# A change to a kernel

A Trainium2 kernel in Tile for eight cores. Each change is traced through the code before it is run; then its result is given, and at the end why.

## The reference

~~~python
import numpy as np
import jax
import jax.numpy as jnp
def _softmax(x, axis=-1):
    return jax.nn.softmax(x, axis=axis)
def _gelu(x):
    return jax.nn.gelu(x, approximate=True)
def _silu(x):
    return jax.nn.silu(x)
def _sigmoid(x):
    return jax.nn.sigmoid(x)
def _layernorm(x, axis=-1, eps=1e-05):
    m = jnp.mean(x, axis=axis, keepdims=True)
    v = jnp.var(x, axis=axis, keepdims=True)
    return (x - m) / jnp.sqrt(v + eps)
def _scatter_add(tgt, idx, src, axis=0):
    return tgt.at[idx].add(src)
def _segment_sum(src, seg, n):
    return jax.ops.segment_sum(src, seg, n)
kernel_name = 'mk_macaron_d1_jaxref_r4_28c420'
def setup_float32(seed: int=0):
    np.random.seed(seed)
    _w = jnp.asarray
    def _L0_attn_setup():
        import jax, jax.numpy as jnp
        import numpy as np
        EMB = 256
        HEADS = 16
        HEADSIZE = EMB // HEADS
        EPS = 1e-05
        def _layernorm(x, g, b):
            m = jnp.mean(x, axis=-1, keepdims=True)
            v = jnp.mean((x - m) ** 2, axis=-1, keepdims=True)
            return (x - m) * jax.lax.rsqrt(v + EPS) * g + b
        key = jax.random.key(0)
        ks = jax.random.split(key, 6)
        B, T = (4, 512)
        s = 1.0 / np.sqrt(EMB)
        return {'x': jax.random.normal(ks[0], (B, T, EMB), dtype=jnp.float32), 'Wk': jax.random.normal(ks[1], (EMB, EMB), dtype=jnp.float32) * s, 'Wq': jax.random.normal(ks[2], (EMB, EMB), dtype=jnp.float32) * s, 'Wv': jax.random.normal(ks[3], (EMB, EMB), dtype=jnp.float32) * s, 'Wo': jax.random.normal(ks[4], (EMB, EMB), dtype=jnp.float32) * s, 'bo': jnp.zeros((EMB,), dtype=jnp.float32), 'kln_g': jnp.ones((HEADSIZE,), dtype=jnp.float32), 'kln_b': jnp.zeros((HEADSIZE,), dtype=jnp.float32), 'qln_g': jnp.ones((HEADSIZE,), dtype=jnp.float32), 'qln_b': jnp.zeros((HEADSIZE,), dtype=jnp.float32)}
    _L0_attn_in = _L0_attn_setup()
    def _L0_ffn_setup():
        import jax, jax.numpy as jnp
        import numpy as np
        B, S, D = (8, 1024, 256)
        E, R, K = (6, 16, 2)
        key = jax.random.key(0)
        ks = jax.random.split(key, 9)
        sc = 0.02
        return {'x': jax.random.normal(ks[0], (B, S, D), jnp.float32), 'base_W': jax.random.normal(ks[1], (D, D), jnp.float32) * sc, 'base_b': jax.random.normal(ks[2], (D,), jnp.float32) * sc, 'shared_A': jax.random.normal(ks[3], (R, D), jnp.float32) * sc, 'shared_B': jax.random.normal(ks[4], (D, R), jnp.float32) * sc, 'routed_A': jax.random.normal(ks[5], (E, R, D), jnp.float32) * sc, 'routed_B': jax.random.normal(ks[6], (E, D, R), jnp.float32) * sc, 'router_W': jax.random.normal(ks[7], (E, D), jnp.float32) * sc, 'router_b': jax.random.normal(ks[8], (E,), jnp.float32) * sc}
    _L0_ffn_in = _L0_ffn_setup()
    _d = {'L0_attn_x': _L0_attn_in['x'], 'L0_attn_Wk': _L0_attn_in['Wk'], 'L0_attn_Wq': _L0_attn_in['Wq'], 'L0_attn_Wv': _L0_attn_in['Wv'], 'L0_attn_Wo': _L0_attn_in['Wo'], 'L0_attn_bo': _L0_attn_in['bo'], 'L0_attn_kln_g': _L0_attn_in['kln_g'], 'L0_attn_kln_b': _L0_attn_in['kln_b'], 'L0_attn_qln_g': _L0_attn_in['qln_g'], 'L0_attn_qln_b': _L0_attn_in['qln_b'], 'L0_ffn_base_W': _L0_ffn_in['base_W'], 'L0_ffn_base_b': _L0_ffn_in['base_b'], 'L0_ffn_shared_A': _L0_ffn_in['shared_A'], 'L0_ffn_shared_B': _L0_ffn_in['shared_B'], 'L0_ffn_routed_A': _L0_ffn_in['routed_A'], 'L0_ffn_routed_B': _L0_ffn_in['routed_B'], 'L0_ffn_router_W': _L0_ffn_in['router_W'], 'L0_ffn_router_b': _L0_ffn_in['router_b']}
    _x0 = _d['L0_attn_x']
    _d['L0_attn_x'] = jax.random.normal(jax.random.fold_in(jax.random.key(0), 1), (1, 4096, 256), dtype=_x0.dtype)
    del _x0
    return _d
def reference_float32(L0_attn_x, L0_attn_Wk, L0_attn_Wq, L0_attn_Wv, L0_attn_Wo, L0_attn_bo, L0_attn_kln_g, L0_attn_kln_b, L0_attn_qln_g, L0_attn_qln_b, L0_ffn_base_W, L0_ffn_base_b, L0_ffn_shared_A, L0_ffn_shared_B, L0_ffn_routed_A, L0_ffn_routed_B, L0_ffn_router_W, L0_ffn_router_b):
    def _L0_attn_ref(x, Wk, Wq, Wv, Wo, bo, kln_g, kln_b, qln_g, qln_b):
        import jax, jax.numpy as jnp
        import numpy as np
        EMB = 256
        HEADS = 16
        HEADSIZE = EMB // HEADS
        EPS = 1e-05
        def _layernorm(x, g, b):
            m = jnp.mean(x, axis=-1, keepdims=True)
            v = jnp.mean((x - m) ** 2, axis=-1, keepdims=True)
            return (x - m) * jax.lax.rsqrt(v + EPS) * g + b
        B, T, E = x.shape
        k = jnp.einsum('bte,fe->btf', x, Wk).reshape(B, T, HEADS, HEADSIZE)
        q = jnp.einsum('bte,fe->btf', x, Wq).reshape(B, T, HEADS, HEADSIZE)
        v = jnp.einsum('bte,fe->btf', x, Wv).reshape(B, T, HEADS, HEADSIZE)
        k = _layernorm(k, kln_g, kln_b)
        q = _layernorm(q, qln_g, qln_b)
        scale = E ** (-0.25)
        q = q * scale
        k = k * scale
        dot = jnp.einsum('bihd,bjhd->bhij', q, k)
        causal = jnp.triu(jnp.ones((T, T), dtype=bool), k=1)
        dot = jnp.where(causal, -jnp.inf, dot)
        att = jax.nn.softmax(dot, axis=-1)
        out = jnp.einsum('bhij,bjhd->bihd', att, v).reshape(B, T, E)
        return jnp.einsum('bte,fe->btf', out, Wo) + bo
    def _L0_ffn_ref(x, base_W, base_b, shared_A, shared_B, routed_A, routed_B, router_W, router_b):
        import jax, jax.numpy as jnp
        import numpy as np
        B, S, D = (8, 1024, 256)
        E, R, K = (6, 16, 2)
        base_out = jax.lax.stop_gradient(jnp.einsum('bsi,oi->bso', x, base_W) + base_b)
        shared_out = jnp.einsum('bsr,or->bso', jnp.einsum('bsi,ri->bsr', x, shared_A), shared_B)
        logits = jnp.einsum('bsi,ei->bse', x, router_W) + router_b
        gate = jax.nn.softmax(logits, axis=-1)
        topk_w, topk_i = jax.lax.top_k(gate, K)
        sparse_w = jnp.sum(jax.nn.one_hot(topk_i, E, dtype=gate.dtype) * topk_w[..., None], axis=-2)
        sparse_w = sparse_w / (jnp.sum(sparse_w, axis=-1, keepdims=True) + 1e-06)
        h = jnp.einsum('bsi,eri->bser', x, routed_A)
        routed_outs = jnp.einsum('bser,eor->bseo', h, routed_B)
        routed_out = jnp.einsum('bseo,bse->bso', routed_outs, sparse_w)
        return base_out + shared_out + routed_out
    x = L0_attn_x
    x = x + 0.5 * _L0_ffn_ref(_layernorm(x, axis=-1), L0_ffn_base_W, L0_ffn_base_b, L0_ffn_shared_A, L0_ffn_shared_B, L0_ffn_routed_A, L0_ffn_routed_B, L0_ffn_router_W, L0_ffn_router_b)
    x = x + _L0_attn_ref(_layernorm(x, axis=-1), L0_attn_Wk, L0_attn_Wq, L0_attn_Wv, L0_attn_Wo, L0_attn_bo, L0_attn_kln_g, L0_attn_kln_b, L0_attn_qln_g, L0_attn_qln_b)
    x = x + 0.5 * _L0_ffn_ref(_layernorm(x, axis=-1), L0_ffn_base_W, L0_ffn_base_b, L0_ffn_shared_A, L0_ffn_shared_B, L0_ffn_routed_A, L0_ffn_routed_B, L0_ffn_router_W, L0_ffn_router_b)
    return x
_drawn_inputs = setup_float32
def setup_float32(seed=0):
    import zlib
    import numpy as np
    out = dict(_drawn_inputs(seed))
    spreads = {'L0_attn_bo': (0.0, 0.1),
     'L0_attn_kln_g': (1.0, 0.6),
     'L0_attn_kln_b': (0.0, 2.0),
     'L0_attn_qln_g': (1.0, 0.6),
     'L0_attn_qln_b': (0.0, 2.0)}
    factors = {'L0_attn_Wk': 2.803,
     'L0_attn_Wq': 2.767,
     'L0_ffn_routed_A': 3.387,
     'L0_ffn_routed_B': 3.393,
     'L0_ffn_router_W': 4.249,
     'L0_ffn_router_b': 8.0}
    for name, (base, spread) in spreads.items():
        noise = np.random.default_rng([zlib.crc32(name.encode()), seed]).standard_normal(out[name].shape)
        drawn = base * np.exp(spread * noise) if base else spread * noise
        out[name] = jnp.asarray(drawn.astype(out[name].dtype))
    for name, factor in factors.items():
        out[name] = (out[name] * factor).astype(out[name].dtype)
    return out
def setup_inputs():
    return {k: jnp.asarray(v).astype(jnp.bfloat16) for k, v in setup_float32(0).items()}
def reference(**inputs):
    out = reference_float32(**{k: v.astype(jnp.float32) for k, v in inputs.items()})
    return jax.tree.map(lambda v: v.astype(jnp.bfloat16), out)
~~~

## The kernel

This version passes the check below. Parts that the changes do not touch are left out, as marked.

~~~python
import concourse.bass as bass
import concourse.tile as tile
from concourse import mybir
F32 = mybir.dt.float32
F16 = mybir.dt.float16
BF16 = mybir.dt.bfloat16
I32 = mybir.dt.int32
U32 = mybir.dt.uint32
ALU = mybir.AluOpType
ACTF = mybir.ActivationFunctionType
AX = mybir.AxisListType
GROUP = [list(range(8))]
# ... lines 13 to 16 left out
def kernel(tc, ins, outs):
# ... lines 18 to 25 left out
        tc.psum_pool(name="ps", bufs=1) as ps,
    ):
        MB = ps.tile([128, 512], F32, name="MB")
        ACC = ps.tile([128, 512], F32, name="ACC")
        def b16(bank):
            return bank.bitcast(BF16)
# ... lines 32 to 38 left out
        ball = cp.tile([128, 256], BF16, name="ball")
# ... lines 40 to 44 left out
        bob = cp.tile([128, 256], BF16, name="bob")
# ... lines 46 to 54 left out
        for t, nm in enumerate(("L0_attn_Wq", "L0_attn_Wk", "L0_attn_Wv")):
            nc.sync.dma_start(out=wqkv[:, t, :, :], in_=ins[nm].rearrange("(c p) i -> p c i", p=128))
        nc.sync.dma_start(out=ball[112:113, :], in_=ins["L0_ffn_base_b"][:].unsqueeze(0))
        for t, nm in enumerate(("L0_attn_qln_g", "L0_attn_qln_b", "L0_attn_kln_g", "L0_attn_kln_b")):
            nc.sync.dma_start(out=lnp[:, t, :], in_=ins[nm][:].partition_broadcast(128))
        for t, nm in enumerate(("L0_attn_qln_g", "L0_attn_qln_b", "L0_attn_kln_g", "L0_attn_kln_b")):
# ... lines 61 to 70 left out
        hw = [cp.tile([128, 2, 113], BF16, name=f"hw{i}") for i in range(2)] + \
# ... lines 72 to 77 left out
        ident = cp.tile([128, 128], BF16, name="ident")
        nc.gpsimd.memset(ident[:], 0.0)
        nc.gpsimd.affine_select(out=ident[:], in_=ident[:], pattern=[[-1, 128]], compare_op=ALU.not_equal,
                                fill=1.0, base=0, channel_multiplier=1)
        iota6 = cp.tile([128, 1, 6], F32, name="iota6")
# ... lines 83 to 86 left out
        nc.gpsimd.affine_select(out=perm[:], in_=perm[:], pattern=[[-16, 2], [-32, 4], [-1, 16]],
                                compare_op=ALU.not_equal, fill=1.0, base=0, channel_multiplier=1)
        cent = cp.tile([128, 2, 4, 16], BF16, name="cent")
        nc.gpsimd.memset(cent[:], -1.0 / 16)
        nc.gpsimd.affine_select(out=cent[:], in_=cent[:], pattern=[[-16, 2], [-32, 4], [0, 16]],
                                compare_op=ALU.is_ge, fill=0.0, base=0, channel_multiplier=1)
        nc.gpsimd.affine_select(out=cent[:], in_=cent[:], pattern=[[16, 2], [32, 4], [0, 16]],
                                compare_op=ALU.is_ge, fill=0.0, base=15, channel_multiplier=-1)
        nc.vector.tensor_tensor(cent[:], cent[:], perm[:], ALU.add)
        vones = cp.tile([128, 4, 4, 8], BF16, name="vones")
        nc.gpsimd.memset(vones[:], 1.0 / 16)
        nc.gpsimd.affine_select(out=vones[:], in_=vones[:], pattern=[[0, 4], [0, 4], [-16, 8]],
                                compare_op=ALU.is_ge, fill=0.0, base=0, channel_multiplier=1)
        nc.gpsimd.affine_select(out=vones[:], in_=vones[:], pattern=[[0, 4], [0, 4], [16, 8]],
                                compare_op=ALU.is_ge, fill=0.0, base=15, channel_multiplier=-1)
        for cmp_ in (1, -1):
            nc.gpsimd.affine_select(out=vones[:], in_=vones[:], pattern=[[cmp_, 4], [-cmp_, 4], [0, 8]],
                                    compare_op=ALU.is_ge, fill=0.0, base=0, channel_multiplier=0)
        sel = cp.tile([32, 4, 8, 16], BF16, name="sel")
        nc.gpsimd.memset(sel[:], 0.0)
        nc.gpsimd.affine_select(out=sel[:], in_=sel[:], pattern=[[-8, 4], [-1, 8], [0, 16]],
                                compare_op=ALU.not_equal, fill=1.0, base=0, channel_multiplier=1)
        tile16 = cp.tile([16, 8, 16], BF16, name="tile16")
        nc.gpsimd.memset(tile16[:], 0.0)
        nc.gpsimd.affine_select(out=tile16[:], in_=tile16[:], pattern=[[0, 8], [-1, 16]],
                                compare_op=ALU.not_equal, fill=1.0, base=0, channel_multiplier=1)
# ... lines 113 to 122 left out
        wrhs = cp.tile([128, 2, 374], BF16, name="wrhs")
# ... lines 124 to 135 left out
        class Norm:
            def __init__(self, dsts, srcs, use_act):
                self.d, self.s, self.act, self.T = dsts, srcs, use_act, len(srcs)
                T = self.T
                self.st = wp.tile([128, T, 6], F32, name=f"st{T}")
                self.mv = wp.tile([128, T, 2], F32, name=f"mv{T}")
                self.rs = wp.tile([128, T], F32, name=f"rs{T}")
            def stats(self):
# ... lines 144 to 147 left out
                if self.act:
                    nc.scalar.activation(self.rs[:], self.mv[:, :, 1], ACTF.Ln, bias=epsc[:])
                    nc.scalar.activation(self.rs[:], self.rs[:], ACTF.Exp, scale=-0.5)
                else:
                    nc.vector.tensor_scalar(self.rs[:], self.mv[:, :, 1], EPS, None, ALU.add)
                    nc.gpsimd.tensor_tensor(self.rs[:], self.rs[:], mhalf[:].to_broadcast([128, self.T]), ALU.pow)
            def apply(self):
                for t in range(self.T):
                    nc.vector.tensor_scalar(self.d[t], self.s[t], self.mv[:, t, 0:1], self.rs[:, t:t + 1],
                                            ALU.subtract, ALU.mult)
        class Gate:
            def __init__(self, i, pms, use_act):
                T = len(pms)
# ... lines 161 to 170 stand in the diff
                T, lg, mx, ix, ex = self.T, self.lg, self.mx, self.ix, self.ex
                for t in range(T):
                    nc.vector.tensor_tensor(lg[:, t, 0:6], self.pms[t][:, 112:118], rb[:], ALU.add)
                for t in range(T):
                    nc.vector.max(mx[:, t, :], lg[:, t, :])
                nc.vector.tensor_tensor(ex[:], lg[:, :, 0:6], mx[:, :, 0:1].to_broadcast([128, T, 6]), ALU.subtract)
                if self.act:
                    nc.scalar.activation(ex[:], ex[:], ACTF.Exp)
                else:
# ... lines 180 to 195 stand in the diff
                    nc.vector.scalar_tensor_tensor(
                        hw[self.i][:, t, 0:112].rearrange("p (e r) -> p e r", r=16),
                        self.pms[t][:, 0:112].rearrange("p (e r) -> p e r", r=16), zz[:, t, 2:3],
                        nm[:, t, :].unsqueeze(2).to_broadcast([128, 7, 16]), ALU.mult, ALU.mult)
        x1 = [cp.tile([128, 256], F32, name=f"x1_{g}") for g in range(4)]
# ... lines 201 to 208 stand in the diff
                self.xh2 = wp.tile([128, 2, 256], BF16, name="xhB")
# ... lines 210 to 237 stand in the diff
                                     start=False, stop=True, skip_group_check=True)
            def residual(self):
                for t in range(2):
                    g = 2 * self.pc + t
                    nc.vector.scalar_tensor_tensor(x1[g][:], self.pms[t][:, 0:256], 0.5, x_in[:, g, :],
                                                   ALU.mult, ALU.add)
# ... lines 244 to 254 stand in the diff
            for t in range(3):
                rhs = cent if t < 2 else perm
                for kc in range(2):
                    for ic in range(2):
                        nc.tensor.matmul(T[3 + t][:, 256 * ic + 128 * kc:256 * ic + 128 * kc + 128],
                                         wqkv[:, t, kc, 128 * ic:128 * ic + 128],
                                         rhs[:].rearrange("p h s d -> p (h s d)"), start=True, stop=True)
        def prep_qkv_copy():
            for t in range(3):
                for ic in range(2):
                    srcv = T[3 + t][:, 256 * ic:256 * ic + 256].rearrange("p (k h s) -> p h k s", k=2, h=2)
                    nc.scalar.copy(wqT[:, t, ic, :, :, :], srcv)
        def prep_gb():
            nc.tensor.matmul(MB[:, 0:4], tile16[:].rearrange("p s d -> p (s d)"), lncol[:], start=True, stop=True)
            nc.vector.tensor_scalar(gb[:], MB[:, 0:4], 0.25, None, ALU.mult)
# ... lines 270 to 284 left out
        def bound2():
            nc.vector.tensor_tensor(bs[:, 4:5], bs[:, 4:5], bs[:, 5:6], ALU.add)
            nc.vector.scalar_tensor_tensor(bs[:, 6:7], bs[:, 3:4], 4.0, bs[:, 4:5], ALU.mult, ALU.add)
            nc.vector.tensor_scalar(bs[:, 6:7], bs[:, 6:7], -0.25, None, ALU.mult)
            nc.vector.scalar_tensor_tensor(negu[:], bs[:, 0:1], -1.0 / 16, bs[:, 6:7], ALU.mult, ALU.add)
            nc.vector.tensor_scalar(flag[:], bs[0:1, 6:7], -32.0, None, ALU.is_lt)
        def fill(i):
            nc.vector.tensor_scalar(rqk[i][:, :, 0, :], rqk[i][:, :, 1, :], negu[0:64, :], None, ALU.mult)
        class Qkv:
            def __init__(self, pc, q, k, v, var, bcq, bck):
                self.pc, self.b, self.var, self.bc = pc, (q, k, v), var, (bcq, bck)
                self.rhs = [x2T[pc][:, ic, :, :].rearrange("p t k -> p (t k)") for ic in range(2)]
                self.sq = wp.tile([128, 2, 512], BF16, name="sq")
                self.lv = wp.tile([32, 256], F32, name="lv")
                self.rstd = wp.tile([32, 256], F16, name="rstd")
                self.qc = wp.tile([128, 2, 512], F32, name="qc")
            def mm(self, t):
                for h in range(2):
                    for ic in range(2):
                        nc.tensor.matmul(self.b[t][:, 256 * h:256 * h + 256],
                                         wqT[:, t, ic, h, :, :].rearrange("p k s -> p (k s)"), self.rhs[ic],
                                         start=(ic == 0), stop=(ic == 1))
            def sq_act(self, t):
                nc.scalar.activation(self.sq[:, t, :], self.b[t], ACTF.Square)
            def copy(self, t):
                nc.vector.tensor_copy(self.qc[:, t, :], self.b[t])
            def sq_dve(self, t):
# ... lines 312 to 322 stand in the diff
                for h in range(2):
                    nc.tensor.matmul(self.bc[t][:, 256 * h:256 * h + 256],
                                     sel[:, 2 * t + h, :, :].rearrange("p s d -> p (s d)"), self.rstd[:],
                                     start=True, stop=True)
            def scale(self, t):
                nc.vector.scalar_tensor_tensor(sqk[self.pc][:, :, t, :],
                                               self.qc[:, t, :].rearrange("p (h n) -> p h n", h=2),
                                               gb[:, 2 * t:2 * t + 1],
                                               self.bc[t].rearrange("p (h n) -> p h n", h=2), ALU.mult, ALU.mult)
            def shift(self, t, on_act):
                dst = sqk[self.pc][:, :, t, :]
                if on_act:
                    nc.scalar.activation(dst, dst, ACTF.Identity, bias=gb[:, 2 * t + 1:2 * t + 2])
                else:
                    nc.vector.tensor_scalar(dst, dst, gb[:, 2 * t + 1:2 * t + 2], None, ALU.add)
        def exchange_qkv(pc):
            with tc.collective(replica_groups=GROUP, shared_outs=[rqk[pc][:], rv[pc][:]], sems=2,
                               stream="main") as cc:
                s0, s1 = cc.sems
                n1 = cc.remote_dma_broadcast_einops(
                    rv[pc][:], sv[pc][:], remote_sem=s1, rearrange="R (S d) h n -> S (h d) R n", sizes={"S": 8})
                n0 = 0
                for h in range(2):
                    n0 += cc.remote_dma_broadcast_einops(
                        rqk[pc][32 * h:32 * h + 16, :, :, :].rearrange("d r t n -> d r (t n)"),
                        sqk[pc][:, h, :, :].rearrange("p t n -> p (t n)"),
                        remote_sem=s0, rearrange="R (S d) f -> S d R f", sizes={"S": 8})
                cc.wait_inc(s1, n1, acquire=[rv[pc][:]])
                cc.wait_inc(s0, n0, acquire=[rqk[pc][:]])
        def vprep(pc, bank):
            V = b16(bank)[:, 0:512].rearrange("p (j d) -> p j d", j=16)
            for j in range(16):
                g, r = j // 8, j % 8
                nc.tensor.transpose(V[:, j, :], rv[pc][:, r, 128 * g:128 * g + 128], ident[0:32, 0:32])
            nc.vector.tensor_copy(vaug[pc][:, :, :, 0:16], V.rearrange("p j (h d) -> p j h d", h=2))
        def true_max(pc):
            band = cp.tile([128, 15 * 128], BF16, name=f"band{pc}")
            nc.gpsimd.memset(band[:], 0.0)
            nc.gpsimd.affine_select(out=band[:], in_=band[:], pattern=[[-1, 15 * 128]], compare_op=ALU.is_ge,
                                    fill=-3.0e38, base=7 * 128, channel_multiplier=1)
# ... lines 363 to 366 left out
            for gi in range(2):
                g = 2 * pc + gi
                for h in range(2):
                    with tc.For_i(0, 8) as r:
# ... lines 371 to 388 left out
                        nc.vector.tensor_reduce(maxs[:, 2 * gi + h, bass.ds(r, 1)], mx8[:, 0:2 * g + 2],
                                                axis=AX.X, op=ALU.max)
# ... lines 391 to 394 left out
            ns = cp.tile([32, 128], BF16, name=f"ns{pc}")
# ... lines 396 to 398 left out
            for gi in range(2):
                for h in range(2):
                    j = 8 * (2 * gi + h)
                    nc.sync.dma_start(out=rqk[pc][32 * h + 16:32 * h + 17, :, 0, 128 * gi:128 * gi + 128],
                                      in_=nd[j:j + 8, :].unsqueeze(0))
        def guard(pc):
            with tc.If(unsafe == 1, preferred_fallthrough_block=False):
                true_max(pc)
            nc.sync.dma_start(out=rqk2[pc][64:128, :, :, :], in_=rqk[pc][:])
# ... lines 408 to 411 left out
                nc.gpsimd.tensor_copy(wop[:, fc, :, :, :], wo[:, fc, :].rearrange("p (r h d) -> p h r d", r=8, h=2))
        def prep_wo_pe(bank):
            for fc in range(2):
                for h in range(2):
                    nc.tensor.matmul(bank[:, 256 * h + 128 * fc:256 * h + 128 * fc + 128],
# ... lines 417 to 423 stand in the diff
            return src[p:p + 17, r0 + lo:r0 + lo + w, 0, 128 * (g % 2):128 * (g % 2) + 128]
        def kap(b, h, rep):
            g, r = b // 8, b % 8
            src, p = (rqk2[g // 2], 64 + 32 * h) if rep else (rqk[g // 2], 32 * h)
            return src[p:p + 17, r, 1, 128 * (g % 2):128 * (g % 2) + 128]
        def vap(b, h):
            g, r = b // 8, b % 8
            return vaug[g // 2][:, (g % 2) * 8 + r, h, :]
        chunks = []
        for m in range(8):
            d = 4 * m
            D = [[(m, h, d, 0, 4)] for h in range(2)]
# ... lines 436 to 448 stand in the diff
        done_count = {m: 0 for m in range(8)}
        started = set()
        def halves_of(lo, w):
            res = []
            for half in range(2):
                a, b = max(lo, 2 * half), min(lo + w, 2 * half + 2)
                if a < b:
                    res.append((half, a - 2 * half, a - lo, b - a))
            return res
        total = {m: sum(len(halves_of(lo, w)) for c in chunks for bank in c for (mm, h, b, lo, w) in bank if mm == m)
                 for m in range(8)}
        def do_s(n):
            S = S_[n % 2]
            widths = []
            used = {0: 0, 1: 0}
# ... lines 464 to 470 stand in the diff
                                     start=True, stop=True, tile_position=((64 if rep else 0) + 32 * h, 0))
                    o += 128 * w
# ... lines 473 to 502 stand in the diff
                    o += 128 * w
                    if done_count[m] == total[m]:
                        finish_m(m)
        def finish_m(m):
            g, half = m // 2, m % 2
# ... lines 508 to 527 stand in the diff
            if last:
                nc.scalar.activation(rl[:], ov[:, :, 1, :], ACTF.Ln)
                nc.scalar.activation(rl[:], rl[:], ACTF.Exp, scale=-1.0)
            else:
                nc.vector.reciprocal(rl[:], ov[:, :, 1, :])
            nc.vector.tensor_tensor(on[:], ov[:, :, 0, :], rl[:], ALU.mult)
            yield 1
            po = MB[:, 0:256]
            for h in range(2):
                nc.tensor.matmul(po, on[:, h, :], woT[:, h, :], start=(h == 0), stop=(h == 1))
            x2 = wp.tile([128, 256], F32, name="x2")
            nc.vector.tensor_tensor(x2[:], po, x1b[g][:], ALU.add)
            xh = wp.tile([128, 256], BF16, name="xh")
            nrm = Norm([xh[:]], [x2[:]], last)
# ... lines 542 to 576 stand in the diff
                item[0] -= 1
                while item[0] <= 0:
                    try:
                        item[0] = next(item[1])
# ... lines 581 to 588 stand in the diff
            fb.lora()
# ... lines 590 to 603 stand in the diff
                    q.sq_dve(t)
# ... lines 605 to 628 stand in the diff
                n1a.stats()
# ... lines 630 to 636 stand in the diff
                nc.scalar.copy(ball[0:112, :], T[5][0:112, 0:256])
                prep_qkv_pe()
                ga = fa.gate(True)
                ga.select()
                ga.weigh()
# ... lines 642 to 708 stand in the diff
                do_av(*a)
            while bg:
                pump()
~~~

## The check

Each version is built for the chip and then run in the instruction-level simulator with its race detector on. The run must end, and the outputs must be finite and agree with the reference within bounds. A version can fail by a data race, a semaphore race, a deadlock, NaN or inf, wrong values, a read of memory that it has not written, or a refusal by the build. The simulator fills memory that was never written with NaN and refuses most reads of bytes that still belong to an earlier tile. Tile gives a tile its slot at its first write; tiles of one tag take their slots in the order in which the code first writes them, while other ready work may be reordered; a deadlock over slots is found when the kernel is built.

## Change 1, to the kernel above

~~~diff
--- before.py
+++ after.py
@@ -161,10 +161,8 @@
                 self.i, self.pms, self.act, self.T, self.lg = i, pms, use_act, T, lgp[i]
                 self.mx = wp.tile([128, T, 8], F32, name=f"mx{T}")
                 self.ix = wp.tile([128, T, 8], U32, name=f"ix{T}")
-                self.fx = wp.tile([128, T, 2], F32, name=f"fx{T}")
                 self.ex = wp.tile([128, T, 6], F32, name=f"ex{T}")
-                self.oh = wp.tile([128, T, 6], F32, name=f"oh{T}")
-                self.oh2 = wp.tile([128, T, 6], F32, name=f"oh2{T}")
+                self.oh = wp.tile([128, T, 2, 6], F32, name=f"oh{T}")
                 self.nm = wp.tile([128, T, 7], F32, name=f"nm{T}")
                 self.zz = wp.tile([128, T, 3], F32, name=f"zz{T}")
             def select(self):
@@ -180,16 +178,14 @@
                     nc.gpsimd.tensor_tensor(ex[:], ebase[:].to_broadcast([128, T, 6]), ex[:], ALU.pow)
                 for t in range(T):
                     nc.vector.max_index(ix[:, t, :], mx[:, t, :], lg[:, t, :])
-                nc.vector.tensor_copy(self.fx[:], ix[:, :, 0:2])
-                iot = iota6[:].to_broadcast([128, T, 6])
-                nc.vector.tensor_tensor(self.oh[:], iot, self.fx[:, :, 0:1].to_broadcast([128, T, 6]), ALU.is_equal)
-                nc.vector.tensor_tensor(self.oh2[:], iot, self.fx[:, :, 1:2].to_broadcast([128, T, 6]), ALU.is_equal)
-                nc.vector.tensor_tensor(self.oh[:], self.oh[:], self.oh2[:], ALU.add)
+                nc.vector.tensor_tensor(self.oh[:], iota6[:].unsqueeze(1).to_broadcast([128, T, 2, 6]),
+                                        ix[:, :, 0:2].unsqueeze(3).to_broadcast([128, T, 2, 6]), ALU.is_equal)
             def weigh(self):
-                T, ex, nm, zz = self.T, self.ex, self.nm, self.zz
+                T, ex, nm, zz, oh = self.T, self.ex, self.nm, self.zz, self.oh
+                nc.vector.tensor_tensor(oh[:], oh[:], ex[:].unsqueeze(2).to_broadcast([128, T, 2, 6]), ALU.mult)
                 nc.vector.tensor_reduce(zz[:, :, 0:1], ex[:], axis=AX.X, op=ALU.add)
-                nc.vector.tensor_tensor(nm[:, :, 0:6], ex[:], self.oh[:], ALU.mult)
-                nc.vector.tensor_reduce(zz[:, :, 1:2], nm[:, :, 0:6], axis=AX.X, op=ALU.add)
+                nc.vector.tensor_reduce(zz[:, :, 1:2], oh[:], axis=AX.XY, op=ALU.add)
+                nc.vector.tensor_tensor(nm[:, :, 0:6], oh[:, :, 0, :], oh[:, :, 1, :], ALU.add)
                 nc.vector.scalar_tensor_tensor(nm[:, :, 6:7], zz[:, :, 0:1], 1e-6, zz[:, :, 1:2], ALU.mult, ALU.add)
                 nc.vector.reciprocal(zz[:, :, 2:3], nm[:, :, 6:7])
                 for t in range(T):
@@ -201,8 +197,8 @@
         x1b = [cp.tile([128, 256], F32, name=f"x1b_{g}") for g in range(4)]
         x2T = [cp.tile([128, 2, 2, 128], BF16, name=f"x2T_{i}") for i in range(2)]
         class Ffn1:
-            def __init__(self, pc, tr, tr2, pms):
-                self.pc, self.tr, self.tr2, self.pms = pc, tr, tr2, pms
+            def __init__(self, pc, trs, hcol, pms):
+                self.pc, self.trs, self.hT_ps, self.pms = pc, trs, hcol, pms
                 self.xh = wp.tile([128, 2, 256], BF16, name="xhA")
                 self.xhT = wp.tile([128, 2, 2, 128], BF16, name="xhT")
                 self.hT = wp.tile([128, 256], BF16, name="hT2")
@@ -210,28 +206,28 @@
             def norm1(self):
                 return Norm([self.xh[:, t, :] for t in range(2)], [x_in[:, 2 * self.pc + t, :] for t in range(2)],
                             True)
-            def _transpose(self, tr, xh, dst, split):
+            def _transpose(self, trs, xh, dst, engs):
                 for ic in range(2):
                     for t in range(2):
-                        nc.tensor.transpose(tr[:, 256 * ic + 128 * t:256 * ic + 128 * t + 128],
+                        nc.tensor.transpose(trs[ic][:, 128 * t:128 * t + 128],
                                             xh[:, t, 128 * ic:128 * ic + 128], ident[:])
-                if split:
-                    nc.scalar.copy(dst[:, 0, :, :], tr[:, 0:256].rearrange("p (t k) -> p t k", t=2))
-                    nc.vector.tensor_copy(dst[:, 1, :, :], tr[:, 256:512].rearrange("p (t k) -> p t k", t=2))
-            def tr_in(self, split):
-                self._transpose(self.tr, self.xh, self.xhT, split)
+                for ic in range(2):
+                    engs[ic](dst[:, ic, :, :], trs[ic].rearrange("p (t k) -> p t k", t=2))
+            def tr_in(self, *engs):
+                self._transpose(self.trs, self.xh, self.xhT, engs)
             def mm(self):
-                for t in range(2):
-                    for ic in range(2):
-                        nc.tensor.matmul(self.pms[t][:, 0:374], self.xhT[:, ic, t, :], wrhs[:, ic, :],
-                                         start=(ic == 0), stop=(ic == 1))
+                for lo, hi in ((256, 374), (0, 256)):
+                    for t in range(2):
+                        for ic in range(2):
+                            nc.tensor.matmul(self.pms[t][:, lo:hi], self.xhT[:, ic, t, :], wrhs[:, ic, lo:hi],
+                                             start=(ic == 0), stop=(ic == 1))
             def gate(self, use_act):
                 return Gate(self.pc, [pm[:, 256:374] for pm in self.pms], use_act)
             def tr_h(self):
                 for t in range(2):
-                    nc.tensor.transpose(self.tr2[0:113, 512 + 128 * t:640 + 128 * t], hw[self.pc][:, t, :], ident[:])
+                    nc.tensor.transpose(self.hT_ps[0:113, 128 * t:128 * t + 128], hw[self.pc][:, t, :], ident[:])
             def copy_h(self, eng):
-                eng(self.hT[0:113, :], self.tr2[0:113, 512:768])
+                eng(self.hT[0:113, :], self.hT_ps[0:113, :])
             def lora(self):
                 for t in range(2):
                     nc.tensor.matmul(self.pms[t][:, 0:256], self.hT[0:113, 128 * t:128 * t + 128], ball[0:113, :],
@@ -244,11 +240,8 @@
             def norm2(self, use_act):
                 return Norm([self.xh2[:, t, :] for t in range(2)], [x1[2 * self.pc + t][:] for t in range(2)],
                             use_act)
-            def tr_out(self, tr, split):
-                self._transpose(tr, self.xh2, x2T[self.pc], split)
-            def add_bo(self):
-                for t in range(2):
-                    nc.gpsimd.tensor_tensor(x1b[2 * self.pc + t][:], x1[2 * self.pc + t][:], bob[:], ALU.add)
+            def tr_out(self, trs, *engs):
+                self._transpose(trs, self.xh2, x2T[self.pc], engs)
         wqT = cp.tile([128, 3, 2, 2, 2, 64], BF16, name="wqT")
         gb = cp.tile([128, 4], F32, name="gb")
         def prep_qkv_pe():
@@ -312,11 +305,12 @@
                 nc.vector.tensor_tensor(self.sq[:, t, :], self.qc[:, t, :], self.qc[:, t, :], ALU.mult)
             def copy_v(self, eng):
                 eng(sv[self.pc][:], self.b[2].rearrange("p (h n) -> p h n", h=2))
+            def sum_sq(self, t):
+                for j in (2 * t, 2 * t + 1):
+                    nc.tensor.matmul(self.var[0:32, 0:256], vones[:, j, :, :].rearrange("p a b -> p (a b)"),
+                                     self.sq[:, t, 256 * (j % 2):256 * (j % 2) + 256],
+                                     start=(j == 0), stop=(j == 3))
             def rs(self):
-                for t in range(4):
-                    nc.tensor.matmul(self.var[0:32, 0:256], vones[:, t, :, :].rearrange("p a b -> p (a b)"),
-                                     self.sq[:, t // 2, 256 * (t % 2):256 * (t % 2) + 256],
-                                     start=(t == 0), stop=(t == 3))
                 nc.scalar.activation(self.lv[:], self.var[0:32, 0:256], ACTF.Ln, bias=epsc[0:32, :])
                 nc.scalar.activation(self.rstd[:], self.lv[:], ACTF.Exp, scale=-0.5)
             def spread(self, t):
@@ -417,7 +411,6 @@
                                      wop[:, fc, h, :, :].rearrange("p r d -> p (r d)"), ident[:],
                                      start=True, stop=True)
             nc.vector.tensor_copy(woT[:], bank.rearrange("p (h o) -> p h o", h=2))
-        NARROW = 3
         def qap(m, h, lo, w, rep):
             g, r0 = m // 2, 4 * (m % 2)
             src, p = (rqk2[g // 2], 64 + 32 * h) if rep else (rqk[g // 2], 32 * h)
@@ -436,13 +429,8 @@
             E = [[(m, h, d + 1, 1, 3), (m, h, d + 3, 3, 1)] for h in range(2)]
             Hf = [[(m, h, d + 2, 2, 2)] for h in range(2)]
             full = [[(m, h, b, 0, 4)] for b in range(d) for h in range(2)]
-            if m < NARROW:
-                chunks += [D, E, Hf]
-                width = 2
-            else:
-                chunks += [D + Hf[:1], E + Hf[1:]]
-                width = 3
-            chunks += [full[i:i + width] for i in range(0, len(full), width)]
+            chunks += [D + Hf[:1], E + Hf[1:]]
+            chunks += [full[i:i + 3] for i in range(0, len(full), 3)]
         accs = {}
         osend = [cp.tile([64, 1024], BF16, name=f"osend{i}") for i in range(4)]
         orcv = [cp.tile([128, 4, 128], BF16, name=f"orcv{i}") for i in range(4)]
@@ -464,7 +452,7 @@
             for i, bank in enumerate(chunks[n]):
                 o = 0
                 h0 = bank[0][1]
-                rep = used[h0] > 0
+                rep = n >= 3 and used[h0] > 0
                 used[h0] += 1
                 for (m, h, b, lo, w) in bank:
                     nc.tensor.matmul(S[:, i, o:o + 128 * w], kap(b, h, rep), qap(m, h, lo, w, rep),
@@ -473,30 +461,34 @@
                 widths.append(o)
             P = ppool.tile([128, 1536], BF16, name="P")
             off = sum(widths)
-            if widths == [256, 256]:
-                nc.scalar.activation(P[:, 0:off].rearrange("p (a b) -> p a b", a=2), S[:, 0:2, 0:256], ACTF.Exp)
-            else:
-                nc.scalar.activation(P[:, 0:off], S[:].rearrange("p a b -> p (a b)")[:, 0:off], ACTF.Exp)
-            o = 0
+            nc.scalar.activation(P[:, 0:off], S[:].rearrange("p a b -> p (a b)")[:, 0:off], ACTF.Exp)
+            offs, o = [], 0
             for bank in chunks[n]:
                 for (m, h, b, lo, w) in bank:
                     if b >= 4 * m:
-                        nc.gpsimd.affine_select(out=P[:, o:o + 128], in_=P[:, o:o + 128], pattern=[[1, 128]],
-                                                compare_op=ALU.is_ge, fill=0.0, base=0, channel_multiplier=-1)
+                        offs.append(o)
                     o += 128 * w
+            for cls in (0, 384):
+                mine = [f for f in offs if f % 512 == cls]
+                if mine:
+                    k = len(mine)
+                    blk = P[:].rearrange("p (a b) -> p a b", b=512)[:, mine[0] // 512:mine[0] // 512 + k, cls:cls + 128]
+                    nc.gpsimd.affine_select(out=blk, in_=blk, pattern=[[0, k], [1, 128]], compare_op=ALU.is_ge,
+                                            fill=0.0, base=0, channel_multiplier=-1)
             return P
         def do_av(n, P):
             o = 0
             for bank in chunks[n]:
                 for (m, h, b, lo, w) in bank:
                     if m not in accs:
-                        accs[m] = ACC[:, 256 * (m % 2):256 * (m % 2) + 256]
+                        a = ACC[:, 256 * (m % 2):256 * (m % 2) + 256]
+                        accs[m] = (a, MB[:, 0:256] if m == 7 else a)
                     for (half, c0, po_, hwid) in halves_of(lo, w):
                         cg = h + 2 * half
                         first = (m, cg) not in started
                         started.add((m, cg))
                         done_count[m] += 1
-                        nc.tensor.matmul(accs[m][32 * cg:32 * cg + 32, 128 * c0:128 * c0 + 128 * hwid], vap(b, h),
+                        nc.tensor.matmul(accs[m][half][32 * cg:32 * cg + 32, 128 * c0:128 * c0 + 128 * hwid], vap(b, h),
                                          P[:, o + 128 * po_:o + 128 * (po_ + hwid)], start=first,
                                          stop=(done_count[m] > total[m] - 4),
                                          tile_position=(0, 32 * cg), skip_group_check=True)
@@ -508,20 +500,25 @@
             a = accs[m]
             for q in range(2):
                 (nc.scalar.copy if m == 7 and q else nc.vector.tensor_copy)(
-                    osend[g][:, 512 * half + 256 * q:512 * half + 256 * q + 256], a[64 * q:64 * q + 64, :])
+                    osend[g][:, 512 * half + 256 * q:512 * half + 256 * q + 256], a[q][64 * q:64 * q + 64, :])
             if half:
                 bg.append([1, tail(g)])
-        xs = [cp.tile([128, 256], BF16, name=f"xs{g}") for g in range(4)]
-        xg = [cp.tile([128, 8, 256], BF16, name=f"xg{g}") for g in range(4)]
+        xs = [cp.tile([128, 2 if g == 3 else 1, 128 if g == 3 else 256], BF16, name=f"xs{g}") for g in range(4)]
+        xg = [[cp.tile([128, 8, 128 if g == 3 else 256], BF16, name=f"xg{g}{j}") for j in range(2 if g == 3 else 1)]
+              for g in range(4)]
+        state = {"second": False}
         def tail(g):
             last = g == 3
+            while not state["second"]:
+                yield 1
+            nc.gpsimd.tensor_tensor(x1b[g][:], x1[g][:], bob[:], ALU.add)
             with tc.collective(replica_groups=GROUP, shared_outs=[orcv[g][:]], sems=1, stream="main") as cc:
                 (s,) = cc.sems
                 n = cc.remote_dma_broadcast_einops(
                     orcv[g][:], osend[g][:], remote_sem=s,
                     rearrange="R (q d) (S n) -> S (R d) q n", sizes={"S": 8, "d": 16})
                 cc.wait_inc(s, n, acquire=[orcv[g][:]])
-            yield 4 if g else 14
+            yield 4
             ov = orcv[g][:].rearrange("p (h o) n -> p h o n", o=2)
             on = wp.tile([128, 2, 128], BF16, name="on")
             rl = wp.tile([128, 2, 128], F32, name="rl")
@@ -542,35 +539,45 @@
             nrm.stats()
             nrm.apply()
             yield 3
-            tp = b16(MB[:])[:, 0:256]
+            tps = [b16(MB[:])[:, 0:128], b16(ACC[:])[:, 0:128] if last else b16(MB[:])[:, 128:256]]
             for ic in range(2):
-                nc.tensor.transpose(tp[:, 128 * ic:128 * ic + 128], xh[:, 128 * ic:128 * ic + 128], ident[:])
+                nc.tensor.transpose(tps[ic], xh[:, 128 * ic:128 * ic + 128], ident[:])
             xT = wp.tile([128, 2, 128], BF16, name="xT3")
-            nc.vector.tensor_copy(xT[:], tp.rearrange("p (c n) -> p c n", c=2))
-            yield 1
-            pm = ACC[:] if last else MB[:]
             for ic in range(2):
-                nc.tensor.matmul(pm[:, 0:374], xT[:, ic, :], wrhs[:, ic, :], start=(ic == 0), stop=(ic == 1))
+                (nc.scalar.copy if last and ic else nc.vector.tensor_copy)(xT[:, ic, :], tps[ic])
+            yield 1
+            pm = MB[:]
+            for lo, hi in ((256, 374), (0, 256)):
+                for ic in range(2):
+                    nc.tensor.matmul(pm[:, lo:hi], xT[:, ic, :], wrhs[:, ic, lo:hi], start=(ic == 0), stop=(ic == 1))
             gt = Gate(2 + g % 2, [pm[:, 256:374]], last)
             gt.select()
             gt.weigh()
             x2b = wp.tile([128, 256], F32, name="x2b")
             nc.vector.scalar_tensor_tensor(x2b[:], pm[:, 0:256], 0.5, x2[:], ALU.mult, ALU.add)
             yield 4
-            ht = b16(MB[:])[:, 0:128]
+            ht = b16(ACC[:] if last else MB[:])[:, 0:128]
             nc.tensor.transpose(ht[0:113, :], hw[2 + g % 2][:, 0, :], ident[:])
             hT = wp.tile([128, 128], BF16, name="hT")
             (nc.scalar.copy if last else nc.vector.tensor_copy)(hT[0:113, :], ht[0:113, :])
             yield 1
-            pl = MB[:, 0:256]
-            nc.tensor.matmul(pl, hT[0:113, :], ball[0:113, :], start=True, stop=True)
-            nc.vector.scalar_tensor_tensor(xs[g][:], pl, 0.5, x2b[:], ALU.mult, ALU.add)
-            yield 1
-            with tc.collective(replica_groups=GROUP, shared_outs=[xg[g][:]], sems=1, stream="main") as cc:
-                (s,) = cc.sems
-                n = cc.remote_dma_broadcast_einops(xg[g][:], xs[g][:], remote_sem=s, repeat="R p f -> S p R f")
-                cc.wait_inc(s, n, acquire=[xg[g][:]])
-            nc.sync.dma_start(out=out.rearrange("o (g r p) d -> g p (o r) d", g=4, r=8)[g], in_=xg[g][:])
+            ov = out.rearrange("o (g r p) d -> g p (o r) d", g=4, r=8)[g]
+            parts = 2 if last else 1
+            w = 256 // parts
+            pls = [MB[:], ACC[:]]
+            for j in range(parts):
+                pl = pls[j][:, 0:w]
+                nc.tensor.matmul(pl, hT[0:113, :], ball[0:113, w * j:w * j + w], start=True, stop=True)
+                nc.vector.scalar_tensor_tensor(xs[g][:, j, :], pl, 0.5, x2b[:, w * j:w * j + w], ALU.mult, ALU.add)
+            yield 1
+            with tc.collective(replica_groups=GROUP, shared_outs=[a[:] for a in xg[g]], sems=parts,
+                               stream="main") as cc:
+                ns = [cc.remote_dma_broadcast_einops(xg[g][j][:], xs[g][:, j, :], remote_sem=cc.sems[j],
+                                                     repeat="R p f -> S p R f") for j in range(parts)]
+                for j in range(parts):
+                    cc.wait_inc(cc.sems[j], ns[j], acquire=[xg[g][j][:]])
+            for j in range(parts):
+                (nc.sync, nc.scalar)[j].dma_start(out=ov[:, :, w * j:w * j + w], in_=xg[g][j][:])
         bg = []
         def pump():
             for item in list(bg):
@@ -581,8 +588,7 @@
                     except StopIteration:
                         bg.remove(item)
                         break
-        def second_piece(gt):
-            fb.tr2 = b16(X[:])
+        def second_piece():
             fb.tr_h()
             fb.copy_h(nc.vector.tensor_copy)
             yield 1
@@ -590,14 +596,15 @@
             fb.residual()
             n2 = fb.norm2(False)
             n2.stats()
+            yield 1
+            vprep(0, MB[:])
             n2.apply()
-            fb.add_bo()
-            yield 3
-            fb.tr_out(b16(X[:]), False)
-            nc.vector.tensor_copy(x2T[1][:], b16(X[:])[:, 0:512].rearrange("p (c t k) -> p c t k", c=2, t=2))
-            yield 1
-            q = Qkv(1, X[:], Y[:], MB[:], MB[:], X[:], Y[:])
-            for t in range(3):
+            fill(1)
+            yield 2
+            fb.tr_out([b16(MB[:])[:, 0:256], b16(MB[:])[:, 256:512]], nc.vector.tensor_copy, nc.vector.tensor_copy)
+            yield 1
+            q = Qkv(1, MB[:], MB[:], MB[:], MB[:], MB[:], MB[:])
+            for t in (0, 1, 2):
                 q.mm(t)
                 if t < 2:
                     q.copy(t)
@@ -605,24 +612,30 @@
                 else:
                     q.copy_v(nc.vector.tensor_copy)
                 yield 1
-            yield 2
+            q.sum_sq(0)
+            q.sum_sq(1)
+            yield 1
             q.rs()
             yield 1
             for t in range(2):
                 q.spread(t)
                 q.scale(t)
                 q.shift(t, False)
-            yield 2
+                yield 1
             exchange_qkv(1)
-            yield 1
             prep_wo_pe(MB[:])
             yield 4
             guard(1)
+            vprep(1, MB[:])
+            state["second"] = True
         with tc.manual_schedule():
             with tc.psum_pool(name="p1", bufs=1) as p1:
                 T = [p1.tile([128, 512], F32, name=f"T{i}") for i in range(6)]
-                fa = Ffn1(0, b16(T[0][:]), b16(T[0][:]), [T[1][:], T[2][:]])
-                fb = Ffn1(1, b16(T[0][:]), None, [MB[:], ACC[:]])
+                act, dve = nc.scalar.copy, nc.vector.tensor_copy
+                fa = Ffn1(0, [b16(T[0][:])[:, 0:256], b16(T[5][:])[:, 0:256]], b16(T[0][:])[:, 512:768],
+                          [T[1][:], T[2][:]])
+                fb = Ffn1(1, [b16(T[0][:])[:, 0:256], b16(T[0][:])[:, 256:512]], b16(MB[:])[:, 748:1004],
+                          [MB[:], ACC[:]])
                 n1a = fa.norm1()
                 n1b = fb.norm1()
                 prep_ffn_pe()
@@ -630,7 +643,7 @@
                 nc.vector.tensor_copy(wrhs[:, :, 256:374], T[4][:, 0:236].rearrange("p (c o) -> p c o", c=2))
                 nc.scalar.copy(wrhs[:, :, 0:256], T[3][:].rearrange("p (c o) -> p c o", c=2))
                 n1a.apply()
-                fa.tr_in(True)
+                fa.tr_in(act, dve)
                 fa.mm()
                 n1b.stats()
                 prep_b_pe()
@@ -642,67 +655,52 @@
                 prep_qkv_copy()
                 fa.tr_h()
                 prep_gb()
-                fa.copy_h(nc.scalar.copy)
+                fa.copy_h(act)
                 n1b.apply()
                 fa.lora()
-                fb.tr_in(True)
                 fa.residual()
-                fb.mm()
+                fb.tr_in(act, act)
                 n2a = fa.norm2(True)
                 n2a.stats()
+                fb.mm()
+                n2a.apply()
+                fa.tr_out([b16(T[0][:])[:, 0:256], b16(T[1][:])[:, 0:256]], act, dve)
                 bound1()
-                n2a.apply()
-                fa.tr_out(b16(T[0][:]), True)
                 qa = Qkv(0, T[3][:], T[4][:], T[5][:], T[1][:], T[2][:], T[0][:])
                 for t in range(2):
                     qa.mm(t)
                     qa.sq_act(t)
                     qa.copy(t)
+                    if t:
+                        bound2()
+                qa.sum_sq(0)
+                qa.sum_sq(1)
                 qa.mm(2)
                 qa.rs()
-                bound2()
                 fill(0)
-                qa.copy_v(nc.scalar.copy)
-                gtb = fb.gate(True)
-                gtb.select()
                 for t in range(2):
                     qa.spread(t)
+                qa.copy_v(act)
                 qa.scale(0)
                 qa.shift(0, True)
                 qa.scale(1)
                 qa.shift(1, False)
                 exchange_qkv(0)
+                gtb = fb.gate(True)
+                gtb.select()
                 gtb.weigh()
-                fill(1)
-                fa.add_bo()
                 prep_wo()
                 unsafe = nc.values_load(flag[0:1, 0:1], min_val=0, max_val=1,
                                         skip_runtime_bounds_check_because="0 or 1")
                 guard(0)
-            bg.append([1, second_piece(gtb)])
+            bg.append([1, second_piece()])
             pend = []
-            wide = [c[0][0][0] >= NARROW for c in chunks].index(True)
-            with tc.psum_pool(name="p2", bufs=1, reuse_waits="tile") as p2:
-                S_ = [p2.tile([128, 2, 512], F32, name=f"S2{i}") for i in range(2)]
-                X = p2.tile([128, 512], F32, name="X")
-                Y = p2.tile([128, 512], F32, name="Y")
-                for n in range(wide):
-                    P = do_s(n)
-                    if n == 1:
-                        vprep(0, Y[:])
-                    pend.append((n, P))
-                    if len(pend) > 2:
-                        do_av(*pend.pop(0))
-                    pump()
-            first4 = [c[0][0][0] for c in chunks].index(4)
             with tc.psum_pool(name="p3", bufs=1, reuse_waits="tile") as p3:
                 S_ = [p3.tile([128, 3, 512], F32, name=f"S3{i}") for i in range(2)]
-                for n in range(wide, len(chunks)):
-                    if n == first4:
-                        vprep(1, MB[:])
+                for n in range(len(chunks)):
                     P = do_s(n)
                     pend.append((n, P))
-                    if len(pend) > 2:
+                    while len(pend) > (3 if n < 5 else 2):
                         do_av(*pend.pop(0))
                     pump()
             for a in pend:
~~~

### Trace

1. Hunks, in order.
   - Gate: `oh` becomes [128,T,2,6]; `fx` and `oh2` go.
   - Ffn1: transposes go to a list `trs`. `mm` runs columns 256:374, then 0:256. `tr_h` writes `hT_ps`. `add_bo` moves into `tail`.
   - Qkv: `sum_sq` is split out of `rs`.
   - `NARROW` goes; every m gets three-bank chunks; `rep` needs n >= 3.
   - `do_s`: one `affine_select` per offset class.
   - `do_av`/`finish_m`: for m == 7 the second half accumulates in `MB[:, 0:256]`.
   - `xs`/`xg`: g = 3 is split in two. `tail` waits on `state["second"]`; for g = 3 its second input transpose (ic = 1) and its `ht` transpose use ACC.
   - `second_piece`: its transposes and its `Qkv` all in MB.
   - Pool p2 with X and Y goes; S3 (2 × 3 banks) serves all chunks.

2. Gate. `iota6` [128,1,6] unsqueezed gives [128,1,1,6], broadcast to [128,T,2,6]. `ix[:, :, 0:2].unsqueeze(3)` gives [128,T,2,1], a U32 stream that VectorE converts to fp32; the values 0 to 5 are exact. `weigh` multiplies `oh` by `ex`, sums over XY into `zz[:, :, 1:2]` and adds the two picks into `nm`. The arithmetic equals the old one.

3. Chunk loop. The first chunk of m is D0 (512), D1 (512), Hf0 (256). Its offsets 0, 512 and 1024 are all class 0, k = 3. The second has 384+128, 384+128, 256: class 0 at 0, 512, 1024 and class 384 at 384 and 896, k = 2. Both strided blocks lie within P's 1536 columns, and the pattern `[[0, k], [1, 128]]` repeats the triangular mask. Only the last bank is short, so `[:, 0:off]` has no unwritten gap. For m = 7 the 56 full banks make 18 chunks of 3 and one of 2. This closes.

4. Are operands written before use? Chunks per m are 2, 5, 8, 10, 13, 16, 18, 21, so m = 4 starts at n = 25 and m = 7 at n = 72. `second_piece` segments fall on pumps 1, 2, 3, 5, 6, 7, 8, 9, 10, 11, 12, 13, 17. `vprep(0, MB[:])` runs on pump 3, after n = 2; the first `do_av` comes at n = 3, when `pend` reaches 4. `guard(1)` and `vprep(1, ...)` run on pump 17, well before n = 25. `fill(1)` on pump 3 precedes `exchange_qkv(1)` on pump 13. All are in time.

5. Does fb still hold ACC when `do_av` starts? fb's `pms` are `[MB[:], ACC[:]]`, and `residual` reads them on pump 2. The first attention matmul into ACC is issued at n = 3. The order is right.

6. m = 7 in MB: can a tail matmul with start=True clear its bits midway? Tail 2 starts when m = 5 ends: chunk 53 is consumed at n = 55. Its segments then fall on iterations 55, 59, 60, 63, 64, 68, 69, 70; the last MB use, `pl`, is at 69. The first m = 7 `do_av` (chunk 72) comes at n = 74. Tail 3 is queued only after m = 7 is evacuated. Within ACC, m finishes before m + 1 begins. No interleaving remains.

7. `second_piece`'s `q` on a single bank: q.mm(0), copy, q.mm(1), copy, q.mm(2), copy, then `sum_sq`, whose four matmuls start at j = 0 and stop at j = 3 with nothing between. Each `spread` is followed by its `scale` read. Tile adds the waits for reuse of the bank. For qa, `sum_sq` accumulates in T[1] while `mm(2)` goes to T[5], a separate bank. No fault.

8. `tr_h` for fb in MB. Bytes: bf16 columns 748 to 1004 are bytes 1496 to 2008 of the 2 KiB bank; fb's products fill fp32 columns 0:374, bytes 0 to 1496. The data do not overlap, and 1496 is a multiple of 4. What of the written bits? Sequence in MB:
   - `fb.mm`: columns 256:374 with start=(ic == 0), then columns 0:256 likewise; bits of 0:256 end up set and the base product sits there.
   - `gtb.select` reads MB columns 368:374 and `gtb.weigh` scales from columns 256:368.
   - pump 1, `tr_h`: two bf16 transposes with 113 output partitions, into MB.
   - pump 2, `lora`: matmul into `self.pms[t][:, 0:256]` with `start=False, stop=True, skip_group_check=True`, meant to add to the base product.

   The Trainium skill's PSUM page states that a PE transpose of 1- or 2-byte elements, whatever its flag, clears the bank's bits as a first matmul does. That region is the whole 2 KiB bank on each written quadrant; 113 partitions round up to all four. So MB columns 0:256 have clear bits when `lora` for t = 0 arrives.

9. Does a line restore the bits? Between `tr_h` and `lora` stands only `copy_h`, a VectorE copy to SBUF. The PSUM page says a matmul without start overwrites where the bit is clear, and that such a transpose did not set bits on its own outputs. Thus t = 0 gets only `hT @ ball`; the product with `wrhs[:, :, 0:256]` is lost. For t = 1, in ACC, no transpose intervenes and the sum is right. The replaced version used `b16(X[:])`, another bank; fa still uses T[0] beside T[1] and T[2].

10. Size of the loss: `residual` forms x1[2] = 0.5 · MB + x_in. `L0_ffn_base_W` is drawn at 0.02 over 256 normalised inputs, so the lost product has a spread near 0.32, about 0.16 after halving. It hits every row of g = 2 and flows into its queries, keys, values and residual. All values stay finite, and no unwritten byte is read.

11. Remaining places. Tails take `x2b` out of `pm` before the `ht` transpose and run `pl` with start=True, so they need no kept bits. The split final exchange has its own semaphore per part, and `xs[g][:, j, :]` is written before the sends. PSUM holds MB, ACC and six S3 banks: eight. The interiors of `bound1`, `prep_b_pe` and `true_max` are left out.

12. Weighing: one fault, certain on every schedule since program order fixes mm, transpose, lora on TensorE. The forecast is finite but wrong values, with some doubt over how the simulator applies a transpose to the bits.

Verdict before the run: it gives wrong values (chance of passing: 17 in 100).

### Result

The version gave wrong values.

~~~text
AssertionError: relative error 7.579063e-02 > 2e-2
assert 0.07579062608107773 < 0.02
~~~

## Trying a fix

Steps 8 to 10 found it: the relative error 7.579063e-02 against 2e-2 fits g = 2 losing its base product in MB. The repair needs a bank holding no open sum; T[0] is idle after qa.scale(1), while p3 leaves none spare.

~~~diff
--- before.py
+++ after.py
@@ -590,6 +590,4 @@
                         break
         def second_piece():
-            fb.tr_h()
-            fb.copy_h(nc.vector.tensor_copy)
             yield 1
             fb.lora()
@@ -635,5 +633,5 @@
                 fa = Ffn1(0, [b16(T[0][:])[:, 0:256], b16(T[5][:])[:, 0:256]], b16(T[0][:])[:, 512:768],
                           [T[1][:], T[2][:]])
-                fb = Ffn1(1, [b16(T[0][:])[:, 0:256], b16(T[0][:])[:, 256:512]], b16(MB[:])[:, 748:1004],
+                fb = Ffn1(1, [b16(T[0][:])[:, 0:256], b16(T[0][:])[:, 256:512]], b16(T[0][:])[:, 512:768],
                           [MB[:], ACC[:]])
                 n1a = fa.norm1()
@@ -690,4 +688,6 @@
                 gtb.select()
                 gtb.weigh()
+                fb.tr_h()
+                fb.copy_h(dve)
                 prep_wo()
                 unsafe = nc.values_load(flag[0:1, 0:1], min_val=0, max_val=1,
~~~

The transposes now clear bits only in T[0], so both lora matmuls add to kept products in MB and ACC. hw[1] is complete after gtb.weigh, and copy_h reads T[0] inside p1. The retained yield leaves the pump counts unchanged. fb.hT is written after fa.lora has used the tile of the same tag. PSUM still totals eight banks. The remaining risk is a smaller wrong value hidden by this loss, or a left-out use of these banks. Chance of passing: 89 in 100.

The patched version passed the check.

The pass bears out the bank rule for MB; a chip did not run it. The patch cures the fault: `lora` adds to kept products. It gives up the placement in MB, and it issues fb's transposes before `guard(0)` instead of after `do_s(0)`. "p3 leaves none spare" holds for allocation, but `S_[1]` is unwritten until `do_s(1)`, so a bank of it could serve. The hunks were not tested singly.

## Why change 1 failed

By a rule from the Trainium skill's PSUM page, a PE transpose of 2-byte elements clears the written bits of its whole bank on every quadrant it writes, so disjoint bytes do not protect an open sum. Before the change fb's transposes went to `b16(X[:])`, a bank that held none of the sums which `lora` continues. By that page a trn2 chip would lose the term too (not run).

The trace in hindsight. The forecast was right. Steps 8 and 9 decided it, and the result settles the doubt in step 12 over how the simulator applies a transpose to the bits.

Step 9 is false where it says that only `copy_h` stands between `tr_h` and `lora`: `do_s(1)` also issues its score matmuls between pumps 1 and 2, but they write the score pool's banks and leave MB's bits alone, so the conclusion holds. Step 10's size of the loss, about 0.16, is an estimate from the drawn scale. Step 11 left unprinted interiors open.

To carry over. When a PE transpose of 1- or 2-byte elements is moved into a PSUM bank where a later matmul with `start=False` must still add, check on trn2 the written bits of the whole bank on every quadrant that the transpose writes, since disjoint bytes do not protect the partial sum.
